# A change to a kernel

A Trainium2 kernel in raw Bass for eight cores. Each change is traced through the code before it is run; then its result is given, and at the end why.

## The inputs

From the reference program:

~~~python
kernel_name = 'mk_seq_postln_d1_jaxref_1024_0dbc5d'
def setup_inputs(seed: int = 0):
    np.random.seed(seed)
    _w = jnp.asarray
    def _L0_attn_setup():
        import jax, jax.numpy as jnp
        import numpy as np
        B, L, D, H = (4, 4096, 1024, 16)
        HD = D // H
        SCALE = 1.0 / np.sqrt(HD)
        key = jax.random.key(seed)
        ks = jax.random.split(key, 6)
        x = jax.random.normal(ks[0], (B, L, D), dtype=jnp.float32)
        Wqkv_w = jax.random.normal(ks[1], (3 * D, D), dtype=jnp.float32) * (1.0 / np.sqrt(D))
        Wqkv_b = jax.random.normal(ks[2], (3 * D,), dtype=jnp.float32) * 0.02
        out_w = jax.random.normal(ks[3], (D, D), dtype=jnp.float32) * (1.0 / np.sqrt(D))
        out_b = jax.random.normal(ks[4], (D,), dtype=jnp.float32) * 0.02
        gamma_raw = jax.random.uniform(ks[5], (H,), dtype=jnp.float32, minval=0.0, maxval=2.0)
        return {'x': x, 'Wqkv_w': Wqkv_w, 'Wqkv_b': Wqkv_b, 'out_w': out_w, 'out_b': out_b, 'gamma_raw': gamma_raw}
    _L0_attn_in = _L0_attn_setup()
    def _L0_ffn_setup():
        import jax, jax.numpy as jnp
        import numpy as np
        D_IN, D_HID = (1024, 4096)
        def _ternary(key, shape):
            return jax.random.randint(key, shape, -1, 2).astype(jnp.float32)
        def _tlin(x, w, s):
            return jnp.einsum('bsi,oi->bso', x, w) * s
        key = jax.random.key(seed)
        ks = jax.random.split(key, 12)
        inv = lambda fan: 1.0 / np.sqrt(fan).astype(np.float32)
        return {'x': jax.random.normal(ks[0], (4, 2048, D_IN), dtype=jnp.float32), 'w1_w': _ternary(ks[1], (D_HID, D_IN)), 'w1_s': jax.random.uniform(ks[2], (D_HID,), dtype=jnp.float32) * inv(D_IN), 'w2_w': _ternary(ks[3], (D_HID, D_IN)), 'w2_s': jax.random.uniform(ks[4], (D_HID,), dtype=jnp.float32) * inv(D_IN), 'h1_w': _ternary(ks[5], (D_HID, D_HID)), 'h1_s': jax.random.uniform(ks[6], (D_HID,), dtype=jnp.float32) * inv(D_HID), 'h2_w': _ternary(ks[7], (D_HID, D_HID)), 'h2_s': jax.random.uniform(ks[8], (D_HID,), dtype=jnp.float32) * inv(D_HID), 'w3_w': _ternary(ks[9], (D_IN, D_HID)), 'w3_s': jax.random.uniform(ks[10], (D_IN,), dtype=jnp.float32) * inv(D_HID)}
    _L0_ffn_in = _L0_ffn_setup()
    _d = {
        "L0_attn_x": _L0_attn_in["x"],
        "L0_attn_Wqkv_w": _L0_attn_in["Wqkv_w"],
        "L0_attn_Wqkv_b": _L0_attn_in["Wqkv_b"],
        "L0_attn_out_w": _L0_attn_in["out_w"],
        "L0_attn_out_b": _L0_attn_in["out_b"],
        "L0_attn_gamma_raw": _L0_attn_in["gamma_raw"],
        "L0_ffn_w1_w": _L0_ffn_in["w1_w"],
        "L0_ffn_w1_s": _L0_ffn_in["w1_s"],
        "L0_ffn_w2_w": _L0_ffn_in["w2_w"],
        "L0_ffn_w2_s": _L0_ffn_in["w2_s"],
        "L0_ffn_h1_w": _L0_ffn_in["h1_w"],
        "L0_ffn_h1_s": _L0_ffn_in["h1_s"],
        "L0_ffn_h2_w": _L0_ffn_in["h2_w"],
        "L0_ffn_h2_s": _L0_ffn_in["h2_s"],
        "L0_ffn_w3_w": _L0_ffn_in["w3_w"],
        "L0_ffn_w3_s": _L0_ffn_in["w3_s"],
    }
    _x0 = _d["L0_attn_x"]
    _d["L0_attn_x"] = jax.random.normal(jax.random.fold_in(jax.random.key(seed), 1), (8, 2048, 1024), dtype=_x0.dtype)
    del _x0
    return _d
~~~

## The kernel

This version passes the check below. Parts that the changes do not touch are left out, as marked.

~~~python
import numpy as np
from contextlib import ExitStack
import concourse.bass as bass
import concourse.mybir as mybir
from concourse.bass_utils import run_bass_kernel_spmd
F32 = mybir.dt.float32
BF16 = mybir.dt.bfloat16
AF = mybir.ActivationFunctionType
ALU = mybir.AluOpType
D = 1024
T = 2048
H = 16
# ... lines 13 to 18 left out
for _n, _w in (("qkb", 16), ("outb", 8), ("s1", 32), ("s2", 32), ("s1h", 32), ("s2h", 32), ("s3", 8),
# ... lines 20 to 30 left out
def q_tiles(w):
    return [("qk", w, ot) for ot in range(8)]
def k_tiles(w):
    return [("qk", w, ot) for ot in range(8, 16)]
def v_tiles(w):
    return [("v", w, i) for i in range(8)]
# ... lines 37 to 49 stand in the diff
    if role in ("A11", "A12", "A21"):
        if g == 0 and role == "A21":
            return 10
        return PAIR_A[tb][("A11", "A12", "A21").index(role)][g % 2]
    if g == 0 and role == "A22":
        return 11
    return ROUND[(g + ("A22", "S5", "S2", "S1").index(role)) % 4]
def tile_order():
    tiles = v_tiles(0) + q_tiles(0) + k_tiles(0)
    first = []
    u0 = u_tiles(0)
    for w in range(NW):
        first.append(len(tiles))
# ... lines 63 to 66 left out
        elif w + 1 < NW:
# ... lines 68 to 71 left out
    after = len(tiles)
# ... lines 73 to 79 left out
    return tiles, first, after, ends
def panel_of(tile):
    tb, ot = tile[1:3]
    return tb * 32 + 2 * (ot % 16) + ot // 16
def build():
    nc = bass.Bass("TRN2", target_bir_lowering=False)
    def din(name, shape, dtype=F32):
        return nc.dram_tensor(name, list(shape), dtype, kind="ExternalInput").ap()
# ... lines 88 to 93 left out
    h2p = din("h2p", (32, 128, 4096))
    w3p = din("w3p", (8, 128, 4096))
    cfp = din("cfp", (128, NCF))
# ... lines 97 to 103 stand in the diff
    RING = (6, 7, 0, 1, 2, 3, 4, 5)
    def bank_of(d):
        if d < PRE:
# ... lines 107 to 114 left out
    BANK = [bank_of(d) for d in range(NT)]
    USE = []
    seen = [0] * 8
    UEND = []
    for d, b in enumerate(BANK):
        if d in ENDS:
            UEND.append(list(seen))
# ... lines 122 to 130 left out
    with ExitStack() as ctx:
        e = ctx.enter_context
        R = e(nc.sbuf_tensor("R", [128, 65536], BF16))
# ... lines 134 to 138 left out
        TP = e(nc.sbuf_tensor("TP", [128, 1024], BF16))
# ... lines 140 to 143 left out
        LOGG = e(nc.sbuf_tensor("LOGG", [128, 16], F32))
        GCC = e(nc.sbuf_tensor("GCC", [128, 16], F32))
        PS = [e(nc.psum_tensor(f"PS{i}", [128, 512], F32)) for i in range(8)]
        def sem(name):
            return e(nc.semaphore(name))
        d_cf, d_cb, d_vb, d_ow, d_xr, d_out, d_vw = (
            sem("d_cf"), sem("d_cb"), sem("d_vb"), sem("d_ow"), sem("d_xr"), sem("d_out"), sem("d_vw"))
        d_xv = [sem(f"d_xv{i}") for i in range(8)]
        d_q = [sem(f"d_q{i}") for i in range(4)]
        d_k = [sem(f"d_k{i}") for i in range(4)]
        d_x1 = [sem(f"d_x1{i}") for i in range(2)]
        d_x = [None, None, sem("d_x2"), sem("d_x3")]
        d_wt = [sem(f"d_wt{i}") for i in range(4)]
# ... lines 157 to 166 stand in the diff
        v_tab, v_qt, v_m, v_kw, v_sg, v_st = (
            sem("v_tab"), sem("v_qt"), sem("v_m"), sem("v_kw"), sem("v_sg"), sem("v_st"))
        v_sq, v_mrs, v_ap, v_nrm = sem("v_sq"), sem("v_mrs"), sem("v_ap"), sem("v_nrm")
        s_gate, s_tab, s_y, s_sb, s_rb, s_ln, s_rs = (
            sem("s_gate"), sem("s_tab"), sem("s_y"), sem("s_sb"), sem("s_rb"), sem("s_ln"), sem("s_rs"))
        def cf(name, i=0, n=None):
            o, w = CF[name]
            return CFS[:, o + i: o + i + (w if n is None else n)]
        IDENT = CBS[:, 0:128]
        ONESM = CBS[:, 128:256]
# ... lines 177 to 179 left out
        KT = PS[7][:].bitcast(BF16)
        SC = (PS[3], PS[4])
        YB, KVB = PS[5], PS[6]
# ... lines 183 to 194 left out
        KTW = R0a[:, 26624:27648]
# ... lines 196 to 220 left out
        ONESF = CFS[:, CF["tri"][0]:CF["tri"][0] + 128]
        def place(p, i0, n):
            if p < 7:
                return Ra[:, 0:57344].rearrange("p (i q) -> p i q", q=3584)[:, i0:i0 + n, p * 512:p * 512 + 512]
            return X1T[:, (p - 7) * 8192:(p - 6) * 8192].rearrange("p (i q) -> p i q", q=512)[:, i0:i0 + n, :]
        def opnd(kind, tb, o, i):
            p = PLACE[kind, tb][o]
            a = i * 3584 + p * 512
            return Ra[:, a:a + 512] if p < 7 else X1T[:, (p - 7) * 8192 + i * 512:(p - 7) * 8192 + i * 512 + 512]
        def unit(u, o=0, n=2048):
            if u < 8:
                return PB[:, u * 2048 + o:u * 2048 + o + n]
            return Ra[:, 57344 + (u - 8) * 2048 + o:57344 + (u - 8) * 2048 + o + n]
# ... lines 234 to 237 left out
        def x1(tb, th, c):
# ... lines 239 to 241 left out
            return unit(XU[q // 4], (q % 4) * 512, 512)
        def r2(n, oc):
            a = ((n % 2) * 8 + oc) * 1792 + ROWS_AT[(n - 4) // 2] * 256
# ... lines 245 to 256 left out
            return RS[:] if n < 4 else (unit_f(9, 0), unit_f(10, 1))[n % 2]
        ACC = (VR[:], RS[:])
        ACCQ = (unit_f(11, 0), unit_f(11, 1))
        SQ = TP[:].bitcast(F32)
        TB12, TB21 = TP[:, 0:512], TP[:, 512:1024]
        EB, CB, MC = TMPA[:, 0:512], TMPA[:, 512:1024], MB[:]
        def banks(G):
            return [PS[3 * (G % 2) + i][:] for i in range(3)]
        def gh(tb, g):
            return tb * 32 + g
        def ln_src(n, oc):
            return AT[("op", n, oc)]
        def tmpa(j):
            return TMPA[:, (j % 2) * 512:(j % 2) * 512 + 512]
        def evac(d):
            return ev[BANK[d]], USE[d] + 1
# ... lines 273 to 279 left out
        def _(q):
# ... lines 281 to 290 left out
            for w in range(NW):
                q.wait_ge(v_nrm, 8 * (w + 1))
                q.dma_start(out=x1d[:, w * 4096:(w + 1) * 4096], in_=X1T[:, w * 4096:(w + 1) * 4096]).then_inc(d_xs, 16)
            def store_rows(n):
                for oc in range(8):
                    q.wait_ge(v_nrm, 8 * n + oc + 1)
                    q.dma_start(out=yTr[:, oc, (n - 4) * TW:(n - 3) * TW], in_=ln_row(n, oc)).then_inc(d_out, 16)
            q.wait_ge(d_xs, 64)
            for tb in range(2):
# ... lines 300 to 312 stand in the diff
                    if m > 0:
                        q.wait_ge(v_r, 16 * tb + 4 * m)
                    q.dma_start(out=unit(10).rearrange("p (w c t) -> p w c t", w=2, c=2),
# ... lines 316 to 322 stand in the diff
            q.wait_ge(d_out, 16 * 32)
        @block.gpsimd
        def _(g):
# ... lines 326 to 328 left out
            def load_w2(src, done):
                g.dma_start(out=R1a[:, 16384:24576].rearrange("p (c o) -> p c o", c=8), in_=src).then_inc(done, 16)
            def panel(n):
                tb, j = n // 32, n % 32
                if j >= 4:
                    g.wait_ge(p_dn, PLAST[n - 4] + 1)
# ... lines 335 to 341 stand in the diff
                return src[m + (step if role[1] == "2" else 0)][:, 0:2048] if role[2] == "1" else \
                    src[m + (step if role[1] == "2" else 0)][:, 2048:4096]
            def load_block(tb, i, role):
                kind, m = GROUPS[i]
                g.dma_start(out=unit(unit_of(tb, i, role)), in_=block_of(kind, m, role)).then_inc(d_a[role][i % 2], 16)
# ... lines 347 to 350 left out
            for i, done in ((0, d_q), (1, d_k)):
                for j in range(4):
                    o = i * 8192 + j * 2048
                    g.dma_start(out=PB[:, o:o + 2048].rearrange("p (c o) -> p c o", c=2),
                                in_=wTr[:, 2 * j:2 * j + 2, i * 1024:(i + 1) * 1024]).then_inc(done[j], 16)
# ... lines 356 to 362 left out
            for w in (2, 3):
                g.wait_ge(p_dn, AT[("op", w - 2, 7)] + 1)
                load_w2(wv, d_vw)
# ... lines 366 to 372 stand in the diff
                            g.wait_ge(v_m, 2 * NCH)
                            g.wait_ge(v_qt, NCH)
                            g.wait_ge(v_kw, NCH)
                        else:
                            g.wait_ge(v_nrm, 48)
                        for role in ("A11", "A12", "A21", "A22"):
                            load_block(tb, 0, role)
                    panel(tb * 32 + j)
                g.wait_ge(p_dn, ENDS[tb])
                for role in ("A11", "A12", "A21"):
# ... lines 383 to 392 stand in the diff
            def dense(d):
                tl = TILES[d]
                kind = tl[0]
# ... lines 396 to 398 left out
                if ENDS[0] <= d < ENDS[0] + 8 and BANK[d] < 6:
                    t.wait_ge(v_r, 12 if BANK[d] < 3 else 16)
                if d >= ENDS[1] and BANK[d] < 6:
                    t.wait_ge(v_r, 16 + 12)
                if USE[d] > 0:
                    t.wait_ge(ev[BANK[d]], USE[d])
                bank = PS[BANK[d]][:]
                if kind == "qk":
                    w, ot = tl[1], tl[2]
                    if ot == 0 and w >= 2:
                        t.wait_ge(d_x[w], 16)
                    for c in range(8):
                        mm = t.matmul(bank, qkwt(ot, c), xs(w, c), start=(c == 0), stop=(c == 7))
                elif kind == "v":
# ... lines 413 to 415 left out
                    for c in range(8):
                        if tl[2] == 0 and w == 1 and c % 4 == 0:
                            t.wait_ge(d_x1[c // 4], 16)
                        mm = t.matmul(bank, xs(w, c)[:, tt * 128:tt * 128 + 128], w2(c, ih * 512, 512),
                                      start=(c == 0), stop=(c == 7))
                elif kind == "op":
# ... lines 422 to 426 left out
                    for c in range(8):
                        mm = t.matmul(bank, w2(c, oc * 128, 128), yw(w, c), start=(c == 0), stop=(c == 7))
                elif kind in ("lm", "lq") and tl[1] >= 4:
                    n = tl[1]
                    t.wait_ge(v_ac if kind == "lm" else v_q, 14 * ((n - 4) // 2) + 13 + n % 2)
                    mm = t.matmul(bank, ONESF, (ACC if kind == "lm" else ACCQ)[n % 2], start=True, stop=True)
                elif kind in ("lm", "lq"):
                    n = tl[1]
                    t.wait_ge(s_rb, 8 * n + 8)
                    for c in range(8):
                        mm = t.matmul(bank, ONESM, ln_b(n, c) if kind == "lm" else ln_q(n, c),
                                      start=(c == 0), stop=(c == 7))
                else:
                    tb, ot, th, wi = tl[1:]
# ... lines 441 to 445 left out
                    for c in range(8):
                        mm = t.matmul(bank, unit(4 + k % 4, wi * 1024 + c * 128, 128), x1(tb, th, c),
                                      start=(c == 0), stop=(c == 7))
                mm.then_inc(p_dn, 1)
            def scores(c, g):
# ... lines 451 to 453 left out
                for i in range(4):
                    for p0 in (0, 64):
                        mm = t.matmul(SC[p0 // 64][:, i * 128:i * 128 + 128],
# ... lines 457 to 460 left out
            def ktrans(c):
# ... lines 462 to 467 left out
                for pr in range(8):
                    mm = t.transpose(KT[:, pr * 128:pr * 128 + 128], kw(c // 4, pr, (c % 4) * 128, 128), IDENT)
                mm.then_inc(p_tr, 1)
            def yout(c, g):
# ... lines 472 to 478 left out
                for i in range(4):
# ... lines 480 to 483 left out
                    for p0 in (0, 64):
                        mm = t.matmul(YB[p0:p0 + 64, i * 128:i * 128 + 128], vw(w, cl, pr * 128 + p0, 64),
# ... lines 486 to 488 left out
            def kvout(c):
# ... lines 490 to 493 left out
                for pr in range(8):
                    for p0 in (0, 64):
                        mm = t.matmul(KVB[p0:p0 + 64, pr * 64:pr * 64 + 64], KTW[:, pr * 128 + p0:pr * 128 + p0 + 64],
                                      vw(w, cl, pr * 128 + p0, 64), start=True, stop=True, tile_position=(0, p0))
                mm.then_inc(p_kv, 1)
            def first_round(r):
                for c in range(8):
                    if r == 0:
                        t.wait_ge(d_xv[c], 32)
                    elif c % 2 == 0:
                        t.wait_ge((d_q, d_k)[r - 1][c // 2], 16)
                    for i in range(8):
                        d = r * 8 + i
                        bank = PS[BANK[d]][:]
                        if c == 0 and r > 0:
                            t.wait_ge(ev[BANK[d]], USE[d])
                        if r == 0:
                            mm = t.matmul(bank, xs(0, c)[:, (i // 2) * 128:(i // 2) * 128 + 128],
                                          w2(c, (i % 2) * 512, 512), start=(c == 0), stop=(c == 7),
                                          skip_group_check=True)
                        else:
                            mm = t.matmul(bank, qkwt(r * 8 - 8 + i, c), xs(0, c), start=(c == 0), stop=(c == 7),
# ... lines 516 to 570 stand in the diff
                d = STEP0[w]
                for d in range(d, d + LEAD[w]):
                    dense(d)
# ... lines 574 to 599 left out
            t.wait_ge(s_y, 2 * NCH)
            t.wait_ge(v_st, NCH)
            t.wait_ge(v_kw, NCH)
# ... lines 603 to 613 stand in the diff
        def _(v):
            def dense_out(d):
                tl = TILES[d]
                kind = tl[0]
                bank = PS[BANK[d]][:]
                done = ev[BANK[d]]
                if kind == "qk" and tl[1] == 0 and tl[2] % 2 == 0:
                    ot = tl[2]
                    v.wait_ge(p_dn, d + 1)
                    v.tensor_scalar(qw(0, ot) if ot < 8 else kw(0, ot - 8), bank, cf("qkb", ot, 1), None, ALU.add
                                    ).then_inc(done, 1)
                elif kind == "v":
                    w, tt, ih = tl[1], tl[2] // 2, tl[2] % 2
                    v.wait_ge(p_dn, d + 1)
                    v.tensor_tensor(vw(w, tt, ih * 512, 512), bank, TMPA[:, ih * 512:ih * 512 + 512], ALU.add
                                    ).then_inc(done, 1)
                elif kind == "op":
# ... lines 631 to 649 left out
                elif kind == "u" and tl[4] == 1:
                    tb, ot, th = tl[1:4]
                    v.wait_ge(p_dn, d + 1)
                    v.wait_ge(*evac(d - 1))
                    i = ot % 16
                    dst = ((opnd("h1", tb, B11, i), TB12), (TB21, opnd("h1", tb, B22, i)))[ot // 16][th]
                    if 16 * tb + i > 0:
                        v.wait_ge(v_tu, 16 * tb + i)
                    if tb == 1 and i == 0:
                        v.wait_ge(v_q, 14)
                    v.scalar_tensor_tensor(dst, bank, cf("s2", ot, 1), tmpa(PAIRNO[d]), ALU.mult, ALU.mult
                                           ).then_inc(done, 1)
                    if ot >= 16 and th == 1:
                        b11, b22 = opnd("h1", tb, B11, i), opnd("h1", tb, B22, i)
                        for src in ((i, 0), (i, 1), (i + 16, 0), (i + 16, 1)):
                            v.wait_ge(*evac(AT[("u", tb, src[0], src[1], 1)]))
                        v.tensor_tensor(opnd("h1", tb, T1, i), b11, b22, ALU.add)
                        v.tensor_tensor(opnd("h1", tb, T4, i), b11, TB21, ALU.subtract)
                        v.tensor_tensor(opnd("h1", tb, T3, i), b22, TB12, ALU.subtract)
                        v.tensor_tensor(opnd("h1", tb, T7, i), TB21, b22, ALU.add)
                        v.tensor_tensor(opnd("h1", tb, T6, i), b11, TB12, ALU.add).then_inc(v_tu, 1)
            def sum_s5(tb, g):
# ... lines 672 to 721 stand in the diff
                n, oc = row_of(tb, m, k)
                o = ((n % 2) * 2 + (oc >= 4)) * 512
                if k == 0:
                    v.wait_ge(d_res, 16 * (4 * tb + m + 1))
                v.scalar_tensor_tensor(r2(n, oc), src, cf("s3", oc, 1), unit(10, o, 512), ALU.mult, ALU.add
                                       ).then_inc(v_r, 1)
                if m > 0 or k >= 2:
                    v.wait_ge(v_r, 16 * tb + 4 * m + k + 1)
                    if m == 0:
                        n0, oc0 = row_of(tb, 0, k - 2)
                        v.tensor_tensor(ACC[n % 2], r2(n0, oc0), r2(n, oc), ALU.add).then_inc(v_ac, 1)
                    else:
                        v.wait_ge(v_ac, 14 * tb + 2 + 4 * (m - 1) + k - (2 if k >= 2 else 0) + 0)
                        v.tensor_tensor(ACC[n % 2], ACC[n % 2], r2(n, oc), ALU.add).then_inc(v_ac, 1)
            def squares(tb, m, k):
                n, oc = row_of(tb, m, k)
                if m == 0 and k < 2:
                    return
                done = 14 * tb + (4 * m + k - 2)
                v.wait_ge(s_q, 16 * tb + 4 * m + k + 1)
# ... lines 742 to 800 stand in the diff
            def apply(n, a, b):
                for oc in range(a, b):
# ... lines 803 to 807 left out
            def qscale(c):
# ... lines 809 to 811 left out
                if cl == 0:
                    for ot in (1, 3, 5, 7) if w == 0 else (5, 6, 7):
                        v.wait_ge(*evac(AT[("qk", w, ot)]))
                if c >= 2:
                    v.wait_ge(p_y, 2 * c - 2)
                src = R0a[:, (w % 2) * 12288:(w % 2) * 12288 + 4096].rearrange("p (c t) -> p c t", c=8)
                v.tensor_tensor(qtil(c).rearrange("p (c t) -> p c t", c=8), src[:, :, cl * 128:cl * 128 + 128],
# ... lines 819 to 892 left out
            def first_sums(tb, tl):
                if tl == ("u", tb, 30, 1, 1):
                    sum_s5(tb, 0)
                elif tl == ("u", tb, 15, 1, 1):
                    sum_s2(tb, 0)
                elif tl == ("u", tb, 31, 1, 1):
                    sum_s1(tb, 0)
                    differences(tb, 0)
            todo = None
            for d in range(AFTER, ENDS[0]):
# ... lines 903 to 906 left out
                elif todo and tl[0] == "u" and tl[4] == 1 and d >= todo[1] + 4 and todo[2] < 8:
                    if todo[2] == 0:
                        mean_rstd(3)
                    apply(3, todo[2], todo[2] + 1)
# ... lines 911 to 917 stand in the diff
                tl = TILES[d]
                if tl[0] == "u" and tl[4] == 1 and d >= AT[("lq", 5)] + 4 and rows < 16:
                    n, oc = 4 + rows // 8, rows % 8
                    if oc == 0:
                        mean_rstd(n)
                    apply(n, oc, oc + 1)
# ... lines 924 to 930 stand in the diff
                mean_rstd(n)
                apply(n, 0, 4)
                apply(n, 4, 8)
        @block.scalar
        def _(s):
            def dense_out(d):
                tl = TILES[d]
                kind = tl[0]
                bank = PS[BANK[d]][:]
                done = ev[BANK[d]]
                if kind == "qk" and (tl[1] > 0 or tl[2] % 2 == 1):
                    w, ot = tl[1], tl[2]
                    s.wait_ge(p_dn, d + 1)
                    if ot == 0 and w >= 2:
                        s.wait_ge(v_qt, 4 * (w - 1))
                    s.activation(qw(w, ot) if ot < 8 else kw(w, ot - 8), bank, AF.Identity, bias=cf("qkb", ot, 1)
                                 ).then_inc(done, 1)
                elif kind == "u" and tl[4] == 0:
                    tb, ot, th = tl[1:4]
# ... lines 950 to 958 left out
                    s.activation(tmpa(j), bank, AF.Silu, scale=cf("s1", ot, 1)).then_inc(done, 1)
# ... lines 960 to 965 left out
            def rstd(n):
                s.wait_ge(*evac(AT[("lq", n)]))
                s.activation(var_of(n), var_of(n), AF.Ln, bias=cf("eps")).then_inc(s_ln, 1)
                s.wait_ge(s_ln, n + 1)
                s.activation(rstd_of(n), var_of(n), AF.Exp, scale=-0.5).then_inc(s_rs, 1)
            def square_row(tb, m, k):
                n, oc = ((4 + 2 * tb, m + 4), (5 + 2 * tb, m), (4 + 2 * tb, m), (5 + 2 * tb, m + 4))[k]
                s.wait_ge(v_r, 16 * tb + 4 * m + k + 1)
                if m == 0 and k < 2:
                    dst = ACCQ[n % 2]
                else:
                    dst = SQ
                    done = 14 * tb + 4 * m + k - 2
# ... lines 979 to 1024 stand in the diff
                dst = yw(w, 4 * g, 2048).rearrange("p (c t) -> p c t", c=4)[:, :, cl * 128:cl * 128 + 128]
                s.copy(dst, YB[:].rearrange("p (c t) -> p c t", c=4)).then_inc(s_y, 1)
# ... lines 1027 to 1030 left out
            s.activation(GROW[:], cf("gam"), AF.Sigmoid).then_inc(s_gate, 1)
# ... lines 1032 to 1034 left out
            s.activation(GCC[:], LOGG[:], AF.Exp, scale=128.0).then_inc(s_tab, 1)
            for h in range(H):
                p0, pr = (h % 2) * 64, h // 2
                o = ((pr // 4) * 2 + h % 2) * 512 + (pr % 4) * 128
                s.activation(MSK[:, o:o + 128], cf("emat"), AF.Exp, scale=LOGG[:, h:h + 1])
                s.activation(DQ[p0:p0 + 64, pr * 128:pr * 128 + 128], cf("t1m")[p0:p0 + 64, :], AF.Exp,
                             scale=LOGG[p0:p0 + 64, h:h + 1])
                op = s.activation(WUP[:, h * 64:h * 64 + 64], cf("cvr"), AF.Exp, scale=LOGG[:, h:h + 1],
                                  bias=cf("l0125"))
# ... lines 1044 to 1104 left out
    O, I = w.shape
# ... lines 1106 to 1118 left out
        s1h=_colvec(inputs["L0_ffn_h1_s"]), s2h=_colvec(inputs["L0_ffn_h2_s"]),
# ... lines 1120 to 1149 left out
~~~

## The check

Each version is built for the chip and then run in the instruction-level simulator with its race detector on. The run must end, and the outputs must be finite and agree with the reference within bounds. A version can fail by a data race, a semaphore race, a deadlock, NaN or inf, wrong values, a read of memory that it has not written, or a refusal by the build. The simulator fills memory that was never written with NaN and refuses most reads of bytes that still belong to an earlier tile.

## Change 1, to the kernel above

~~~diff
--- before.py
+++ after.py
@@ -37,13 +37,17 @@
 def u_tiles(tb):
     return [("u", tb, ot, th, wi) for i in range(16) for ot in (i, i + 16) for th in range(2) for wi in range(2)]
 B22, B11, T1, T4, T3, T7, T6 = range(7)
-NP = 7
 GROUPS = [("h1", m) for m in range(16)] + [("h2", m) for m in range(16)] + [("w3", m) for m in range(4)]
 NG = len(GROUPS)
-PLACE = {("h1", 0): (0, 1, 2, 3, 4, 5, 6), ("h2", 0): (7, 8, 2, 0, 1, 3, 4), ("w3", 0): (5, 6, 2, 7, 8, 0, 1),
-         ("h1", 1): (0, 1, 2, 5, 6, 7, 8), ("h2", 1): (3, 4, 2, 0, 1, 5, 6), ("w3", 1): (7, 8, 2, 3, 4, 0, 1)}
-ROWS_AT = {0: 3, 1: 5}
+PLACE = {("h1", 0): (0, 1, 2, 3, 4, 5, 6), ("h2", 0): (7, 8, 2, 3, 4, 0, 1), ("w3", 0): (5, 6, 2, 3, 4, 7, 8),
+         ("h1", 1): (2, 3, 4, 5, 6, 7, 8), ("h2", 1): (0, 1, 4, 5, 6, 2, 3), ("w3", 1): (7, 8, 4, 5, 6, 0, 1)}
+ROWS_AT = {0: 0, 1: 2}
+PLAIN = (16, 32)
 NEXT = {"h1": "h2", "h2": "w3"}
+def prod(tb, g, k=0):
+    return tb * (NG * 7 + 2) + g * 7 + sum(x < g for x in PLAIN) + k
+def seven(tb, g):
+    return tb * (NG - 2) + g - sum(x < g for x in PLAIN)
 PAIR_A = {0: ((2, 7), (3, 8), (1, 9)), 1: ((8, 7), (9, 2), (1, 3))}
 ROUND = (0, 4, 5, 6)
 def unit_of(tb, g, role):
@@ -97,7 +101,7 @@
     cbp = din("cbp", (128, 256), BF16)
     yT = nc.dram_tensor("yT", [D, T], F32, kind="ExternalOutput").ap()
     x1d = nc.dram_tensor("x1d", [128, 16384], BF16, kind="Internal").ap()
-    spd = nc.dram_tensor("spd", [4, 128, 15, 2048], BF16, kind="Internal").ap()
+    spd = nc.dram_tensor("spd", [4, 128, 15, 1024], BF16, kind="Internal").ap()
     TILES, STEP0, AFTER, ENDS = tile_order()
     NT = len(TILES)
     AT = {t: d for d, t in enumerate(TILES)}
@@ -157,10 +161,10 @@
         d_a = {role: [sem(f"d_{role}{i}") for i in range(2)] for role in ("A11", "A12", "A21", "A22")}
         d_xs, d_xu, d_res = sem("d_xs"), sem("d_xu"), sem("d_res")
         d_sp = [sem("d_sp0"), sem("d_sp1")]
-        d_rl = [sem(f"d_rl{i}") for i in range(4)]
+        d_rl = [sem("d_rl0"), sem("d_rl1")]
         p_pr = sem("p_pr")
-        v_s, v_c, v_tu, v_th, v_t1, v_r, v_ac, v_q = (
-            sem("v_s"), sem("v_c"), sem("v_tu"), sem("v_th"), sem("v_t1"), sem("v_r"), sem("v_ac"), sem("v_q"))
+        v_s, v_c, v_tu, v_t, v_r, v_ac, v_q = (
+            sem("v_s"), sem("v_c"), sem("v_tu"), sem("v_t"), sem("v_r"), sem("v_ac"), sem("v_q"))
         s_c, s_g, s_q = sem("s_c"), sem("s_g"), sem("s_q")
         p_dn, p_sc, p_tr, p_y, p_kv = sem("p_dn"), sem("p_sc"), sem("p_tr"), sem("p_y"), sem("p_kv")
         ev = [sem(f"ev{i}") for i in range(8)]
@@ -300,13 +304,12 @@
                 for li, kind in enumerate(("h1", "h2")):
                     k = 2 * tb + li
                     for m in range(15):
-                        q.wait_ge(v_th, 16 * k + m + 1)
-                        q.dma_start(out=spd[k, :, m, :], in_=unit(10 + m % 2)).then_inc(d_sp[m % 2], 16)
+                        q.wait_ge(s_g, 4 * gh(tb, 16 * li + m) + 2)
+                        q.dma_start(out=spd[k, :, m, :], in_=unit(10 + m % 2, 0, 1024)).then_inc(d_sp[m % 2], 16)
                     q.wait_ge(d_sp[0], 16 * 8 * (k + 1))
                     q.wait_ge(d_sp[1], 16 * 7 * (k + 1))
-                    G = tb * NG + 16 * li + 15
-                    for j, (o, done) in enumerate(((T4, 1), (T3, 2), (T7, 4), (T6, 5))):
-                        q.wait_ge(p_pr, NP * G + done)
+                    for j, o in enumerate((T7, T6)):
+                        q.wait_ge(p_pr, prod(tb, 16 * li + 15, j + 1))
                         q.dma_start(out=place(PLACE[NEXT[kind], tb][o], 0, 15),
                                     in_=spd[k, :, :, j * 512:(j + 1) * 512]).then_inc(d_rl[j], 16)
                 for m in range(4):
@@ -316,7 +319,7 @@
                                 in_=x1r[:, 2 * tb:2 * tb + 2, m::4, :]).then_inc(d_res, 16)
                 if tb == 0:
                     for i, u in enumerate(XU):
-                        q.wait_ge(p_pr, NP * 35 + (1 if i == 3 else 0))
+                        q.wait_ge(p_pr, prod(0, 35, 1 if i == 3 else 0))
                         q.dma_start(out=unit(u), in_=x1d[:, 8192 + i * 2048:8192 + (i + 1) * 2048]).then_inc(d_xu, 16)
                 store_rows(4 + 2 * tb)
                 store_rows(5 + 2 * tb)
@@ -335,7 +338,7 @@
                 elif tb == 0:
                     g.wait_ge(p_dn, AT[("qk", 3, 15)] + 1)
                 else:
-                    g.wait_ge(p_pr, NP * 35 + 2 + j)
+                    g.wait_ge(p_pr, prod(0, 35, 2 + j))
                 g.dma_start(out=unit(4 + n % 4), in_=w12[j // 2 + 16 * (j % 2)]).then_inc(d_wt[n % 4], 16)
             def block_of(kind, m, role):
                 src, step = {"h1": (h1p, 16), "h2": (h2p, 16), "w3": (w3p, 4)}[kind]
@@ -366,7 +369,6 @@
                 g.wait_ge(p_dn, AT[("v", w, 7)] + 1)
                 load_w2(outTr, d_ow)
             for tb in range(2):
-                G0 = tb * NG
                 for j in range(32):
                     if j == 24:
                         if tb == 0:
@@ -383,10 +385,10 @@
                     load_block(tb, 1, role)
                 for i in range(1, NG):
                     if i > 1:
-                        g.wait_ge(p_pr, NP * (G0 + i - 1))
+                        g.wait_ge(p_pr, prod(tb, i - 1))
                         for role in ("A11", "A12", "A21"):
                             load_block(tb, i, role)
-                    g.wait_ge(p_pr, NP * (G0 + i - 1) + 1)
+                    g.wait_ge(p_pr, prod(tb, i - 1, 1))
                     load_block(tb, i, "A22")
         @block.tensor
         def _(t):
@@ -516,55 +518,70 @@
                                           skip_group_check=True)
                         if c == 7:
                             mm.then_inc(p_dn, 1)
+            def banks_free(tb, g):
+                if g < 2:
+                    for i in range(3):
+                        t.wait_ge(ev[3 * g + i], UEND[tb][3 * g + i])
+                elif GROUPS[g - 2][0] == "w3":
+                    t.wait_ge(v_r, 16 * tb + 4 * (g - 33))
+                else:
+                    t.wait_ge(s_g, 4 * (gh(tb, g) - 1))
             def products(tb, g):
                 kind, m = GROUPS[g]
-                G = tb * NG + g
-                Y, W, X = banks(G)
-                first = m == 0
-                hh = gh(tb, g)
-                if G % NG < 2:
-                    for i in range(3):
-                        t.wait_ge(ev[3 * (G % 2) + i], UEND[tb][3 * (G % 2) + i])
-                elif GROUPS[g - 2][0] == "w3":
-                    t.wait_ge(v_r, 16 * tb + 4 * (m - 1))
-                else:
-                    t.wait_ge(s_g, 4 * (hh - 1))
+                n = seven(tb, g)
+                Y, W, X = banks(g)
+                banks_free(tb, g)
                 for k, (bank, role, o) in enumerate(((Y, "S5", B22), (W, "S2", B11), (X, "S1", T1), (Y, "A22", T4),
                                                      (W, "A11", T3), (Y, "A12", T7), (W, "A21", T6))):
                     if k < 3:
-                        t.wait_ge(v_s, 5 * G + k + 1)
+                        t.wait_ge(v_s, 5 * n + k + 1)
                     elif k == 3:
-                        t.wait_ge(v_c, 5 * G + 1)
+                        t.wait_ge(v_c, 5 * n + 1)
                         t.wait_ge(d_a["A22"][g % 2], 16 * (18 * tb + g // 2 + 1))
                     elif k == 4:
                         t.wait_ge(d_a["A11"][g % 2], 16 * (18 * tb + g // 2 + 1))
                     elif k == 5:
-                        t.wait_ge(v_c, 5 * G + 2)
-                        t.wait_ge(v_s, 5 * G + 4)
+                        t.wait_ge(v_c, 5 * n + 2)
+                        t.wait_ge(v_s, 5 * n + 4)
                     else:
-                        t.wait_ge(v_c, 5 * G + 3)
-                        t.wait_ge(v_s, 5 * G + 5)
+                        t.wait_ge(v_c, 5 * n + 3)
+                        t.wait_ge(v_s, 5 * n + 5)
+                    if g in (17, 33) and k >= 2:
+                        t.wait_ge(v_t, 10 * tb + (5 if g == 33 else 0) + k - 1)
                     u = unit_of(tb, g, role)
                     for c in range(16):
-                        if first and kind == "h1":
-                            if c == 0 and k == 0:
-                                t.wait_ge(v_tu, 16 * tb + 15)
-                            if c == 15 and k == 0:
-                                t.wait_ge(v_tu, 16 * tb + 16)
-                        elif first:
-                            if c == 0 and k == 0:
-                                t.wait_ge(s_g, 4 * (hh - 1))
-                            if c == 0 and k == 2:
-                                t.wait_ge(v_t1, 2 * tb + (1 if kind == "h2" else 2))
-                            if c == 0 and k > 2:
-                                t.wait_ge(d_rl[k - 3], 16 * (2 * tb + (1 if kind == "h2" else 2)))
-                            if c == 15 and k < 2:
-                                t.wait_ge(s_g, 4 * hh)
-                            if c == 15 and k == 2:
-                                t.wait_ge(v_th, hh)
+                        if g == 0 and k == 0 and c in (0, 15):
+                            t.wait_ge(v_tu, 16 * tb + 15 + c // 15)
                         mm = t.matmul(bank, unit(u, c * 128, 128), opnd(kind, tb, o, c), start=(c == 0 and k < 3),
                                       stop=(c == 15), skip_group_check=True)
                     mm.then_inc(p_pr, 1)
+            def plain(tb, g):
+                kind, m = GROUPS[g]
+                hh = gh(tb, g)
+                Y, W, X = banks(g)
+                Z = PS[6][:]
+                banks_free(tb, g)
+                t.wait_ge(ev[6], UEND[tb][6])
+                for role in ("A11", "A21", "A12", "A22"):
+                    t.wait_ge(d_a[role][g % 2], 16 * (18 * tb + g // 2 + 1))
+                for k, (bank, role, o) in enumerate(((Y, "A11", B11), (Z, "A21", B11), (X, "A12", B22), (W, "A22", B22),
+                                                     (Y, "A12", T7), (Z, "A22", T7), (X, "A11", T6), (W, "A21", T6))):
+                    u = unit_of(tb, g, role)
+                    if k == 0:
+                        t.wait_ge(s_g, 4 * (hh - 1))
+                    elif k in (4, 6):
+                        t.wait_ge(d_rl[k // 2 - 2], 16 * (2 * tb + g // 16))
+                    for c in range(16):
+                        if k == 0 and c == 15:
+                            t.wait_ge(s_g, 4 * hh)
+                        mm = t.matmul(bank, unit(u, c * 128, 128), opnd(kind, tb, o, c), start=(c == 0 and k < 4),
+                                      stop=(c == 15), skip_group_check=True)
+                    mm.then_inc(p_pr, 1)
+            def group(tb, g):
+                if g in PLAIN:
+                    plain(tb, g)
+                else:
+                    products(tb, g)
             for r in range(3):
                 first_round(r)
             for w in range(NW):
@@ -603,11 +620,11 @@
             for d in range(AFTER, ENDS[0]):
                 dense(d)
             for g in range(NG):
-                products(0, g)
+                group(0, g)
             for d in range(ENDS[0], ENDS[1]):
                 dense(d)
             for g in range(NG):
-                products(1, g)
+                group(1, g)
             for d in range(ENDS[1], NT):
                 dense(d)
         @block.vector
@@ -672,50 +689,54 @@
                 v.wait_ge(d_a["A11"][g % 2], 16 * (18 * tb + g // 2 + 1))
                 v.wait_ge(d_a["A12"][g % 2], 16 * (18 * tb + g // 2 + 1))
                 if g > 0:
-                    v.wait_ge(p_pr, NP * (tb * NG + g - 1) + 2)
+                    v.wait_ge(p_pr, prod(tb, g - 1, 2))
                 v.tensor_tensor(unit(unit_of(tb, g, "S5")), unit(unit_of(tb, g, "A11")), unit(unit_of(tb, g, "A12")),
                                 ALU.add).then_inc(v_s, 1)
             def sum_s2(tb, g):
                 v.wait_ge(d_a["A21"][g % 2], 16 * (18 * tb + g // 2 + 1))
                 v.wait_ge(d_a["A22"][g % 2], 16 * (18 * tb + g // 2 + 1))
                 if g > 0:
-                    v.wait_ge(p_pr, NP * (tb * NG + g - 1) + 3)
+                    v.wait_ge(p_pr, prod(tb, g - 1, 3))
                 v.tensor_tensor(unit(unit_of(tb, g, "S2")), unit(unit_of(tb, g, "A21")), unit(unit_of(tb, g, "A22")),
                                 ALU.add).then_inc(v_s, 1)
             def sum_s1(tb, g):
                 if g > 0:
-                    v.wait_ge(p_pr, NP * (tb * NG + g - 1) + 4)
+                    v.wait_ge(p_pr, prod(tb, g - 1, 6 if g - 1 in PLAIN else 4))
                 v.tensor_tensor(unit(unit_of(tb, g, "S1")), unit(unit_of(tb, g, "A11")), unit(unit_of(tb, g, "A22")),
                                 ALU.add).then_inc(v_s, 1)
             def differences(tb, g):
                 a12, a21 = unit(unit_of(tb, g, "A12")), unit(unit_of(tb, g, "A21"))
                 v.tensor_tensor(a12, unit(unit_of(tb, g, "A22")), a12, ALU.subtract).then_inc(v_s, 1)
                 v.tensor_tensor(a21, unit(unit_of(tb, g, "A11")), a21, ALU.subtract).then_inc(v_s, 1)
-            def operand_sums(tb, g):
-                kind, m = GROUPS[g]
-                hh, k = gh(tb, g), 2 * tb + g // 16
-                nxt = NEXT[kind]
-                b11, b22 = opnd(nxt, tb, B11, m), opnd(nxt, tb, B22, m)
-                v.wait_ge(s_g, 4 * hh + 4)
-                if m == 15:
-                    dst = [opnd(nxt, tb, o, 15) for o in (T4, T3, T7, T6)]
-                    v.tensor_tensor(opnd(nxt, tb, T1, 15), b11, b22, ALU.add)
-                else:
-                    dst = [unit(10 + m % 2, j * 512, 512) for j in range(4)]
-                    if m >= 2:
-                        v.wait_ge(d_sp[m % 2], 16 * ((8, 7)[m % 2] * k + m // 2))
-                v.tensor_tensor(dst[0], b11, TB21, ALU.subtract)
-                v.tensor_tensor(dst[1], b22, TB12, ALU.subtract)
-                v.tensor_tensor(dst[2], TB21, b22, ALU.add)
-                v.tensor_tensor(dst[3], b11, TB12, ALU.add).then_inc(v_th, 1)
-            def t1_sums(tb, g):
-                kind, m = GROUPS[g]
-                nxt = NEXT[kind]
-                v.wait_ge(p_pr, NP * (tb * NG + g) + 3)
-                p = PLACE[nxt, tb]
-                for i in (0, 5, 10):
-                    op = v.tensor_tensor(place(p[T1], i, 5), place(p[B11], i, 5), place(p[B22], i, 5), ALU.add)
-                op.then_inc(v_t1, 1)
+            def sum_t1(tb, g):
+                p = PLACE[GROUPS[g][0], tb]
+                v.wait_ge(s_g, 4 * gh(tb, g))
+                v.tensor_tensor(place(p[T1], 0, 8), place(p[B11], 0, 8), place(p[B22], 0, 8), ALU.add)
+                v.tensor_tensor(place(p[T1], 8, 8), place(p[B11], 8, 8), place(p[B22], 8, 8), ALU.add).then_inc(v_t, 1)
+            def diff_t4(tb, g):
+                p = PLACE[GROUPS[g][0], tb]
+                v.wait_ge(d_rl[0], 16 * (2 * tb + g // 16))
+                v.tensor_tensor(place(p[T4], 0, 8), place(p[B11], 0, 8), place(p[T7], 0, 8), ALU.subtract)
+                v.tensor_tensor(place(p[T4], 8, 8), place(p[B11], 8, 8), place(p[T7], 8, 8), ALU.subtract
+                                ).then_inc(v_t, 1)
+            def diff_t3(tb, g):
+                p = PLACE[GROUPS[g][0], tb]
+                v.wait_ge(d_rl[1], 16 * (2 * tb + g // 16))
+                v.tensor_tensor(place(p[T3], 0, 8), place(p[B22], 0, 8), place(p[T6], 0, 8), ALU.subtract)
+                v.tensor_tensor(place(p[T3], 8, 8), place(p[B22], 8, 8), place(p[T6], 8, 8), ALU.subtract
+                                ).then_inc(v_t, 1)
+            def sum_t7(tb, g):
+                p = PLACE[GROUPS[g][0], tb]
+                v.wait_ge(p_pr, prod(tb, g, 6))
+                v.wait_ge(v_t, 10 * tb + 5 * (g // 16 - 1) + 2)
+                v.tensor_tensor(place(p[T7], 0, 8), place(p[T7], 0, 8), place(p[B22], 0, 8), ALU.add)
+                v.tensor_tensor(place(p[T7], 8, 8), place(p[T7], 8, 8), place(p[B22], 8, 8), ALU.add).then_inc(v_t, 1)
+            def sum_t6(tb, g):
+                p = PLACE[GROUPS[g][0], tb]
+                v.wait_ge(p_pr, prod(tb, g, 8))
+                v.wait_ge(v_t, 10 * tb + 5 * (g // 16 - 1) + 3)
+                v.tensor_tensor(place(p[T6], 0, 8), place(p[B11], 0, 8), place(p[T6], 0, 8), ALU.add)
+                v.tensor_tensor(place(p[T6], 8, 8), place(p[B11], 8, 8), place(p[T6], 8, 8), ALU.add).then_inc(v_t, 1)
             def row_of(tb, m, k):
                 return ((4 + 2 * tb, m + 4), (5 + 2 * tb, m), (4 + 2 * tb, m), (5 + 2 * tb, m + 4))[k]
             def residual(tb, m, k, src):
@@ -742,59 +763,81 @@
                 if done - 14 * tb >= 2:
                     v.wait_ge(v_q, done - 1)
                 v.tensor_tensor(ACCQ[n % 2], ACCQ[n % 2], SQ, ALU.add).then_inc(v_q, 1)
+            def plain_out(tb, g):
+                kind, m = GROUPS[g]
+                Y, W, X = banks(g)
+                sum_t1(tb, g)
+                sum_s5(tb, g + 1)
+                sum_s2(tb, g + 1)
+                diff_t4(tb, g)
+                diff_t3(tb, g)
+                if kind == "w3":
+                    v.wait_ge(p_pr, prod(tb, g, 6))
+                    v.wait_ge(d_sp[0], 16 * 8 * (2 * tb + 2))
+                    v.wait_ge(d_sp[1], 16 * 7 * (2 * tb + 2))
+                    residual(tb, m, 0, PS[6][:])
+                sum_s1(tb, g + 1)
+                sum_t7(tb, g)
+                if kind == "w3":
+                    v.wait_ge(p_pr, prod(tb, g, 7))
+                    residual(tb, m, 1, X)
+                    residual(tb, m, 2, Y)
+                    v.wait_ge(p_pr, prod(tb, g, 8))
+                    residual(tb, m, 3, W)
+                    squares(tb, m, 2)
             def combos(tb, g):
                 kind, m = GROUPS[g]
-                G = tb * NG + g
-                Y, W, X = banks(G)
+                n = seven(tb, g)
+                Y, W, X = banks(g)
                 nxt = g + 1 < NG
                 if g > 0:
                     differences(tb, g)
-                if g > 0 and GROUPS[g - 1][0] != "w3":
-                    operand_sums(tb, g - 1)
-                if kind == "w3" and m > 0:
+                if g - 1 in PLAIN:
+                    sum_t6(tb, g - 1)
+                if kind == "w3":
                     squares(tb, m - 1, 3)
-                v.wait_ge(p_pr, NP * G + 2)
-                v.wait_ge(s_c, 2 * G + 1)
+                v.wait_ge(p_pr, prod(tb, g, 2))
+                v.wait_ge(s_c, 2 * n + 1)
                 v.tensor_tensor(EB, W, EB, ALU.add).then_inc(v_c, 1)
-                v.wait_ge(p_pr, NP * G + 4)
-                v.wait_ge(v_c, 5 * G + 1)
+                v.wait_ge(p_pr, prod(tb, g, 4))
+                v.wait_ge(v_c, 5 * n + 1)
                 if kind != "w3" and gh(tb, g) > 0:
                     v.wait_ge(s_g, 4 * (gh(tb, g) - 1) + 1)
                 v.tensor_tensor(CB, EB, Y, ALU.subtract).then_inc(v_c, 1)
                 if kind == "w3":
-                    v.wait_ge(v_c, 5 * G + 2)
-                    if m == 0:
-                        v.wait_ge(d_sp[0], 16 * 8 * (2 * tb + 2))
-                        v.wait_ge(d_sp[1], 16 * 7 * (2 * tb + 2))
+                    v.wait_ge(v_c, 5 * n + 2)
                     residual(tb, m, 0, CB)
-                if nxt:
+                if nxt and g + 1 not in PLAIN:
                     sum_s5(tb, g + 1)
-                v.wait_ge(p_pr, NP * G + 5)
+                v.wait_ge(p_pr, prod(tb, g, 5))
                 v.tensor_tensor(EB, EB, W, ALU.subtract).then_inc(v_c, 1)
                 if kind == "w3":
-                    v.wait_ge(v_c, 5 * G + 3)
+                    v.wait_ge(v_c, 5 * n + 3)
                     residual(tb, m, 1, EB)
                     squares(tb, m, 0)
-                if nxt:
+                if nxt and g + 1 not in PLAIN:
                     sum_s2(tb, g + 1)
                     sum_s1(tb, g + 1)
-                if kind != "w3" and m == 15:
-                    t1_sums(tb, g)
-                v.wait_ge(p_pr, NP * G + 6)
-                v.wait_ge(s_c, 2 * G + 2)
+                v.wait_ge(p_pr, prod(tb, g, 6))
+                v.wait_ge(s_c, 2 * n + 2)
                 v.tensor_tensor(Y, MC, Y, ALU.subtract).then_inc(v_c, 1)
                 if kind == "w3":
-                    v.wait_ge(v_c, 5 * G + 4)
+                    v.wait_ge(v_c, 5 * n + 4)
                     residual(tb, m, 2, Y)
                     squares(tb, m, 1)
-                v.wait_ge(p_pr, NP * G + 7)
+                v.wait_ge(p_pr, prod(tb, g, 7))
                 v.tensor_tensor(W, MC, W, ALU.subtract).then_inc(v_c, 1)
                 if kind == "w3":
-                    v.wait_ge(v_c, 5 * G + 5)
+                    v.wait_ge(v_c, 5 * n + 5)
                     residual(tb, m, 3, W)
                     squares(tb, m, 2)
                     if m == 3:
                         squares(tb, m, 3)
+            def group_out(tb, g):
+                if g in PLAIN:
+                    plain_out(tb, g)
+                else:
+                    combos(tb, g)
             def mean_rstd(n):
                 v.wait_ge(s_rs, n + 1)
                 v.tensor_mul(mean_of(n), mean_of(n), rstd_of(n)).then_inc(v_mrs, 1)
@@ -911,7 +954,7 @@
                     todo[2] += 1
                 first_sums(0, tl)
             for g in range(NG):
-                combos(0, g)
+                group_out(0, g)
             rows = 0
             for d in range(ENDS[0], ENDS[1]):
                 dense_out(d)
@@ -924,7 +967,7 @@
                     rows += 1
                 first_sums(1, tl)
             for g in range(NG):
-                combos(1, g)
+                group_out(1, g)
             for d in range(ENDS[1], NT):
                 dense_out(d)
             for n in (6, 7):
@@ -979,46 +1022,64 @@
                     if done > 0:
                         s.wait_ge(v_q, done)
                 s.activation(dst, r2(n, oc), AF.Square).then_inc(s_q, 1)
-            def group_out(tb, g):
+            def gelus(tb, g, sources):
                 kind, m = GROUPS[g]
-                G = tb * NG + g
                 hh = gh(tb, g)
-                Y, W, X = banks(G)
-                s.wait_ge(p_pr, NP * G + 1)
+                nxt = NEXT[kind]
+                if g == 0:
+                    if tb == 0:
+                        s.wait_ge(d_xs, 64)
+                    else:
+                        s.wait_ge(d_out, 16 * 16)
+                if g == 0:
+                    s.wait_ge(v_s, 5 * seven(tb, 1))
+                if m < 15 and g >= 2:
+                    k = 2 * tb + g // 16
+                    s.wait_ge(d_sp[m % 2], 16 * ((8, 7)[m % 2] * k + m // 2))
+                o21 = opnd(nxt, tb, T7, 15) if m == 15 else unit(10 + m % 2, 0, 512)
+                o12 = opnd(nxt, tb, T6, 15) if m == 15 else unit(10 + m % 2, 512, 512)
+                name = ("s1h", "s2h")[kind == "h2"]
+                for k, (dst, ot) in enumerate(((o21, m + 16), (o12, m), (opnd(nxt, tb, B11, m), m),
+                                               (opnd(nxt, tb, B22, m), m + 16))):
+                    done, count, src = sources[k]
+                    s.wait_ge(done, count)
+                    s.activation(dst, src, AF.Gelu, scale=cf(name, ot, 1)).then_inc(s_g, 1)
+            def group_copies(tb, g):
+                kind, m = GROUPS[g]
+                n = seven(tb, g)
+                hh = gh(tb, g)
+                Y, W, X = banks(g)
+                s.wait_ge(p_pr, prod(tb, g, 1))
                 if g == 0:
                     s.wait_ge(*evac(AT[("u", tb, 31, 0, 1)]))
                     s.wait_ge(*evac(AT[("u", tb, 31, 1, 1)]))
-                elif kind == "w3" and m > 0:
+                elif kind == "w3":
                     s.wait_ge(v_r, 16 * tb + 4 * m - 2)
                 else:
                     s.wait_ge(s_g, 4 * (hh - 1) + 2)
                 s.copy(EB, Y).then_inc(s_c, 1)
-                if kind == "w3" and m > 0:
+                if kind == "w3":
                     square_row(tb, m - 1, 3)
-                s.wait_ge(p_pr, NP * G + 3)
-                if G > 0:
-                    s.wait_ge(v_c, 5 * G)
+                s.wait_ge(p_pr, prod(tb, g, 3))
+                if n > 0:
+                    s.wait_ge(v_c, 5 * n)
                 if g == 0:
                     s.wait_ge(v_nrm, (32, 48)[tb])
                 s.copy(MC, X).then_inc(s_c, 1)
+            def group_out(tb, g):
+                kind, m = GROUPS[g]
+                Y, W, X = banks(g)
+                if g not in PLAIN:
+                    group_copies(tb, g)
                 if kind == "w3":
                     for k in range(3 if m < 3 else 4):
                         square_row(tb, m, k)
-                    return
-                if g == 0:
-                    s.wait_ge(v_tu, 16 * (tb + 1))
-                    if tb == 0:
-                        s.wait_ge(d_xs, 64)
-                    else:
-                        s.wait_ge(d_out, 16 * 16)
+                elif g in PLAIN:
+                    gelus(tb, g, ((p_pr, prod(tb, g, 6), PS[6][:]), (p_pr, prod(tb, g, 7), X), (p_pr, prod(tb, g, 7), Y),
+                                  (p_pr, prod(tb, g, 8), W)))
                 else:
-                    s.wait_ge(v_th, hh)
-                nxt = NEXT[kind]
-                name = ("s1h", "s2h")[kind == "h2"]
-                for k, (dst, src, ot) in enumerate(((TB21, CB, m + 16), (TB12, EB, m),
-                                                    (opnd(nxt, tb, B11, m), Y, m), (opnd(nxt, tb, B22, m), W, m + 16))):
-                    s.wait_ge(v_c, 5 * G + 2 + k)
-                    s.activation(dst, src, AF.Gelu, scale=cf(name, ot, 1)).then_inc(s_g, 1)
+                    n = 5 * seven(tb, g)
+                    gelus(tb, g, ((v_c, n + 2, CB), (v_c, n + 3, EB), (v_c, n + 4, Y), (v_c, n + 5, W)))
             def y_store(c, g):
                 w, cl = c // 4, c % 4
                 s.wait_ge(p_y, 2 * c + g + 1)
~~~

### Trace

1. The diff in order:
   - Constants: `PLACE` and `ROWS_AT` are reassigned, `PLAIN = (16, 32)`, and the counters `prod` and `seven` replace `NP * G`.
   - `spd` shrinks to 1024 columns, `d_rl` to two semaphores, and `v_t` replaces `v_th` and `v_t1`.
   - Sync queue: spills from `unit(10 + m % 2, 0, 1024)` after `s_g`; reloads of T7 and T6 only; XU loads through `prod`.
   - Gpsimd queue: the same loads, counted with `prod`.
   - Tensor: `banks_free`, `products`, and a new `plain` with eight products that uses PS[6].
   - Vector: `sum_t1`, `diff_t4`, `diff_t3`, `sum_t7`, `sum_t6`, `plain_out`; `operand_sums` is gone, with its wait on `s_g` 4*hh+4.
   - Scalar: `gelus` writes units 10 and 11 directly; `group_copies` and `group_out` are split.

2. Counters. `prod(0,16)` = 112, `prod(0,17)` = 112+7+1 = 120, matching the eight increments of `plain`. `prod(1,0)` = 254 = 34*7+2*8. `seven(0,17)` = 16, `seven(0,35)` = 33, `seven(1,0)` = 34. Each seven-product group adds 5 to `v_s`, 5 to `v_c` and 2 to `s_c`; plain groups add none. The counts agree.

3. Is `plain` the right arithmetic? Y = A11·B11 + A12·T7, Z = A21·B11 + A22·T7, X = A12·B22 + A11·T6, W = A22·B22 + A21·T6. With o21 held in T7's place and o12 in T6's, these are C11, C21, C12 and C22. `gelus` takes Z, X, Y, W at product counts 6, 7, 7, 8, and `plain_out` feeds residuals 0..3 from Z, X, Y, W. Each bank opens with `start` at k<4 and accumulates later, as the Trainium skill's page PSUM — Partial Sum Buffer describes. It matches the seven-product results.

4. Is PS[6] ordered? Its first use waits `ev[6]` at `UEND[tb][6]`. Group 32 rewrites it after `banks_free(32)`, which waits for `s_g` 4*31 and so covers group 16's reader. Dense tiles afterwards follow g=34's wait on `v_r` ≥ 16*tb+4, past residual 0. Ordered.

5. Places, tb=0. h1 to h2: T7 reloads into place 0 (old B22, k=0) after product count 1; T6 into place 1 (old B11) after count 2. T1, T4 and T3 go into 2, 3, 4 after `sum_t1` waits `s_g` 64, which implies all products of g=15. h2 to w3: T7 and T6 into 7 and 8, old B22 and B11, again at counts 1 and 2. Rows occupy 0 and 1, whose h2 operands are finished by group 32. For tb=1, h1 uses 2..8 while the rows of tb=0 sit in 0 and 1; the GELUs to 0 and 1 wait for `d_out` 256. These close.

6. `v_t`: the vector issues T1, T4, T3, T7, T6, giving 1..5 per transition. Group 17's k=2..6 wait for 1..5, and group 33 adds 5. `sum_t7` waits `prod(tb,g,6)`, past both T7 reads (k=4, 5); `sum_t6` waits count 8. No cycle: `sum_t6` runs in `combos(17)` before any `v_c` of that group and needs only plain products.

7. A-block slots round a plain group. A22 of 16 is ROUND[0], shared with S5 of 15, and loads after `prod(tb,15,1)`. S1 of 17 also takes ROUND[0] and waits `prod(tb,16,6)`, after A22's k=3 and k=5. S5 and S2 of 17 use slots 2 and 3, left idle by group 16. Fine.

8. Spill buffer, ordinary trips. At m=2, `gelus` waits `d_sp[0]` ≥ 16*(8*k+1), so the m=0 store has read unit 10. At g=16, m=0, k=1 it waits for 128, all eight earlier even stores. The store itself waits for `s_g` 4*gh+2, after o21 and o12. Fine.

9. Spill buffer, first trip. `unit_of` says `if g == 0 and role == "A21": return 10`, and for A22 of g=0 it returns 11. At g=0 `gelus` now writes o21 to `unit(10, 0, 512)` and o12 to `unit(10, 512, 512)`. When is A21's last read from unit 10? `products(0,0)` at k=6 is `(W, "A21", T6)`, and reads `unit(10, c * 128, 128)` for c=0..15, so c=0..3 read exactly o21's bytes and c=4..7 read o12's.

10. What holds the first GELU? Scalar waits: `d_xs` 64, then `v_s` ≥ 5*seven(0,1) = 5, then `v_c` ≥ 2. `v_s` = 5 is the second `differences` instruction, which only *writes* A11−A21 into unit 10 for that product to read. `v_c` = 2 is the CB subtraction, which waits `prod(0,0,4)` = 4. The earlier scalar copy of X waits count 3. None needs product count 7.

11. Does the tensor side order it instead? k=6 waits `v_c` ≥ 3, `v_s` ≥ 5 and its predecessors; `v_c` 3 comes from the vector's EB subtraction after count 5. It never waits for `s_g`. So the scalar write of columns 0..511 and the matmul read of them have no order. Indeed the write may start at `v_c` 2, before k=6 is allowed to start. The second GELU waits only `v_c` 3, the very count that releases k=6, so it too overlaps.

12. Was this covered before? The removed `operand_sums(tb, 0)` wrote unit 10 after `s_g` 4, which required `v_c` 5 and hence product count 7. That chain went with the removed block. The Trainium skill's page Trainium Architecture — The Big Picture states that the engines run in parallel and synchronise only through semaphores, so issue position gives no help.

13. tb=1 repeats it: `v_s` ≥ 5*35 = 175 is again only the differences, and A21 is again unit 10. Unit 11 is first written at g=1 after `v_c` 7, which follows g=0's products; that one is safe.

14. Weighing: counts, places, banks and arithmetic close. One fault stays, on every schedule: at g=0 the ScalarE write of unit 10 is unordered with TensorE's read of A21 in k=6. Wrong values would likely follow, but the race detector meets the unordered pair first. The forecast is a data race in SBUF.

Verdict before the run: it fails with a data race (chance of passing: 4 in 100).

### Result

The version failed with a data race.

~~~text
RaceCondition: Single-core race (core 0)
READ(R) without proper synchronization with prior op WRITE(R) which is Activation instruction #263, but this READ is only synchronized with Activation instructions through #261.
Prior Instruction I-19118 : ACT Activation out=[dt.bfloat16@R_set+61440:[[65536, 128], [1, 512]]] in=[dt.float32@TMPA_set+512:[[1024, 128], [1, 512]], 0, dt.float32@CFS_set+104:[[626, 128], [1, 1]], 0] func=ActivationFunctionType.Gelu  update:S[s_g]++1
Current Instruction I-4860 :  PE Matmult out=[dt.float32@PS1_set:[[512, 128], [1, 512]]] in=[dt.bfloat16@R_set+3072:[[65536, 128], [1, 512]], dt.bfloat16@R_set+61440:[[65536, 128], [1, 128]]] start_tensor_calc=False stop_tensor_calc=False tile_size=(128, 128) tile_position=(0, 0) 
~~~

## Trying a fix

Steps 9 to 12 found this fault. Activation #263 is the CB GELU: it writes unit 10 at `R_set+61440` (57344 + 2 * 2048), where the k=6 matmul into PS1 (W) still reads A21. The GELU must wait for product count 7; the `v_s` wait at g=0 stops at the differences.

~~~diff
--- before.py
+++ after.py
@@ -1033,5 +1033,5 @@
                         s.wait_ge(d_out, 16 * 16)
                 if g == 0:
-                    s.wait_ge(v_s, 5 * seven(tb, 1))
+                    s.wait_ge(p_pr, prod(tb, 0, 7))
                 if m < 15 and g >= 2:
                     k = 2 * tb + g // 16
~~~

Count 7 is released by the last k=6 matmul, so both writes into unit 10 now follow all reads of A21, in both blocks; that product itself waits for `v_s` 5, so the differences stay covered. No cycle appears: k=6 needs `v_c` and `v_s`, and the scalar copies they rest on are issued before the GELUs. The remaining risk is a hidden fault near the plain groups, whose places and counts close. Chance of passing: 87 in 100.

The patched version passed the check.

The pass confirms that the wait for product 7 orders both unit 10 writes after A21's last read (not run on a chip). It cures the fault at `tb` 0 and 1 and keeps the change. The wait need not be on `p_pr` itself: any event ordered after product 7 that does not itself wait for these GELUs would serve, such as `v_c` 5 in block 0, which waits for that product, and so would another free buffer for the GELU's output. Given up is the overlap of group 0's first three GELUs with product 7.

## Why change 1 failed

A semaphore wait protects a buffer's readers only if the counted event follows their last read. The Trainium skill's architecture overview says that engines run in parallel and meet only through semaphores. Before the change, `operand_sums` wrote unit 10 only after its wait for `4 * hh + 4`.

On a chip, the same missing wait could let the product read GELU values in place of A11−A21 and give wrong values (not run).

The trace in hindsight. The forecast was right. Step 10 decided it: the waits before the GELU mark the writing of A11−A21 and product 4, while the reader is product 7. Step 11 closed the other direction, and step 12 named the removed wait. Step 13's second occurrence, at tb=1, is not in the message; the patched version covers it too, because the new wait stands under `g == 0` for both blocks. The closed points on counters, places and PS[6] are consistent with the pass, which keeps those lines.

To carry over. When a buffer's writer moves to another engine at an earlier point, look for the buffer's special early tenant (here A21 of group 0) and check that the new writer's waits cover that tenant's last read, not merely its last write.
